# A change to a kernel

A Trainium2 kernel in raw Bass. Each change is traced through the code before it is run; then its result is given, and at the end why.

## The inputs

The reference program's inputs, by name, type and shape:

~~~text
dense_ctx: float32 [2048, 16]
ids: int32 [2048, 32]
tbl_0: float32 [1250, 64]
tbl_1: float32 [1250, 64]
tbl_2: float32 [1250, 64]
tbl_3: float32 [1250, 64]
tbl_4: float32 [125000, 64]
tbl_5: float32 [125000, 64]
tbl_6: float32 [125000, 64]
tbl_7: float32 [1250, 64]
tbl_8: float32 [1250, 64]
tbl_9: float32 [1250, 64]
tbl_10: float32 [12500, 64]
tbl_11: float32 [1250, 64]
tbl_12: float32 [12500, 64]
tbl_13: float32 [1000, 64]
tbl_14: float32 [1000, 64]
tbl_15: float32 [1000, 64]
tbl_16: float32 [12500, 64]
tbl_17: float32 [1250, 64]
tbl_18: float32 [1250, 64]
tbl_19: float32 [1250, 64]
tbl_20: float32 [12500, 64]
tbl_21: float32 [12500, 64]
tbl_22: float32 [1250, 64]
tbl_23: float32 [1000, 64]
tbl_24: float32 [1000, 64]
tbl_25: float32 [1250, 64]
tbl_26: float32 [1000, 64]
tbl_27: float32 [1250, 64]
tbl_28: float32 [12500, 64]
tbl_29: float32 [1000, 64]
tbl_30: float32 [1000, 64]
tbl_31: float32 [1000, 64]
W_top1: float32 [512, 512]
b_top1: float32 [512]
W_top2: float32 [512, 256]
b_top2: float32 [256]
W_top3: float32 [256, 1]
L0_rec_w: float32 [496, 64, 64]
~~~

## The kernel

This version passes the check below.

~~~python
from contextlib import ExitStack
import concourse.bass as bass
import numpy as np
from concourse import mybir
FIELDS, EMBED, BATCH, DENSE = 32, 64, 2048, 16
H1, H2 = 512, 256
P = 128
TB = 512
TILES = BATCH // TB
BLOCKS = TB // P
TWINS = FIELDS // 2
def pair_row(i, j):
    return i * (2 * FIELDS - i - 1) // 2 + j - i - 1
def chunk_order():
    chunks = []
    for i in range(FIELDS - 2, -1, -1):
        chunks += [("twin", i, m) for m in range(i // 2 + 1, TWINS)]
        if i % 4 == 0:
            chunks.append(("odd", i, i // 4))
    return chunks
CHUNKS = chunk_order()
STEP = 4
STEPS = len(CHUNKS) // STEP
UNITS = len(CHUNKS) // 2
SLOTS = 32 // 2
ZBANKS = 4
TWIN_CHUNKS = [c for c in CHUNKS if c[0] == "twin"]
ODD = FIELDS // 4
LAG = 2
WG = 8
WGROUPS = len(TWIN_CHUNKS) // WG
WCOLS = WG * P
MLP = H1 // P + H2 // P + 1
def chunk_pairs(chunk):
    kind, i, m = chunk
    if kind == "twin":
        return [(i, 2 * m), (i, 2 * m + 1)]
    return [(4 * m, 4 * m + 1), (4 * m + 2, 4 * m + 3)]
def z_row(c, half):
    bank, step, group = c // (STEP * SLOTS), c % (STEP * SLOTS) // STEP, c % STEP
    return bank * P + 32 * group + 2 * step + half
def dense_row(d):
    return (ZBANKS - 1) * P + 32 * (d // 4) + 28 + d % 4
GATHER_RING, MOV_RING, W_RING, RAW_RING, PROD_RING = 8, 6, 8, 3, 6
W_AHEAD = 3
def tile_schedule(first):
    group_end = {}
    seen = 0
    for c, chunk in enumerate(CHUNKS):
        if chunk[0] == "twin":
            seen += 1
            if seen % WG == 0:
                group_end[seen // WG - 1] = c // STEP
    def arrives(k):
        return 2.9 * (k + 1) + 2.7
    if first:
        ev = [("W", 0), ("W", 1), ("T", 0), ("W", 2), ("W", 3), ("W", 4), ("T", 1), ("W", 5), ("W", 6), ("T", 2)]
    else:
        ev = [("W", 0), ("W", 1), ("W", 2), ("T", 0), ("R",), ("Z", ZBANKS - 1), ("T", 1), ("M", 0), ("T", 2),
              ("M", 1)]
    next_t, next_m, next_w, clock = 3, 2, 7 if first else W_AHEAD, arrives(2) + 1.5
    for t in range(STEPS):
        lowest = min(i for _, i, _ in CHUNKS[STEP * t:STEP * t + STEP])
        needed = (FIELDS - 1 - lowest) // 2
        while next_t < TWINS and (
                next_t <= needed or first and clock >= arrives(next_t) and next_t <= needed + 1
                or not first and lowest <= (35 if next_t <= 6 else 33) - 2 * next_t):
            if next_t == needed:
                clock = max(clock, arrives(next_t) + 2.2)
            ev.append(("T", next_t))
            next_t += 1
        ev.append(("S", t))
        clock += 1
        while next_w < WGROUPS and (next_w - W_AHEAD < 0 or group_end[next_w - W_AHEAD] <= t if not first else
                                    next_w < W_RING or group_end[next_w - W_RING] <= t - 1):
            ev.append(("W", next_w))
            next_w += 1
        if next_m < MLP:
            ev.append(("M", next_m))
            next_m += 1
        if t == MLP:
            ev.append(("D",))
        if t >= SLOTS and (t - LAG) % SLOTS == SLOTS - 1:
            ev.append(("Z", t // SLOTS - 1))
    return ev
CHUNK_OF_ODD = {m: c for c, (kind, _, m) in enumerate(CHUNKS) if kind == "odd"}
TWIN_INDEX = {c: n for n, c in enumerate(c for c, x in enumerate(CHUNKS) if x[0] == "twin")}
def last_unit_of_source(i):
    mine = [c for c, (kind, a, m) in enumerate(CHUNKS) if a == i or (kind == "odd" and i == 4 * m + 2)]
    return max(mine) // 2
def last_unit_of_group(g):
    return max(c for c, n in TWIN_INDEX.items() if n // WG == g) // 2
def mov_slot(i):
    return (FIELDS - 2 - i) % MOV_RING
def mov_uses(i):
    slot = mov_slot(i)
    per = len(range(slot, FIELDS - 1, MOV_RING))
    return per, (FIELDS - 2 - i) // MOV_RING + 1
def w_uses(g):
    return len(range(g % W_RING, WGROUPS, W_RING)), g // W_RING + 1
def tower_kernel(nc, ids, tables, dense, w_twin, w_odd, w1, b1, w2, b2, w3, out):
    fp32, f32r, i32 = mybir.dt.float32, mybir.dt.float32r, mybir.dt.int32
    ALU, ACT = mybir.AluOpType, mybir.ActivationFunctionType
    w_split = nc.dram_tensor("w_split", (WGROUPS, P, WCOLS), fp32, kind="Internal").ap()
    with ExitStack() as ctx:
        def sb(name, shape, dt=fp32):
            return ctx.enter_context(nc.sbuf_tensor(name, shape, dt))
        def ps(name, shape):
            return ctx.enter_context(nc.psum_tensor(name, shape, fp32))
        def sem(name):
            return ctx.enter_context(nc.semaphore(name))
        ids_sb = sb("ids_sb", [P, BLOCKS * FIELDS], i32)
        rows = sb("rows", [P, GATHER_RING, BLOCKS, P])
        vT = sb("vT", [P, TWINS, TB])
        v_odd = sb("v_odd", [P, 2, TB])
        halves = sb("halves", [P, 2, 2, TB], f32r)
        mov = sb("mov", [P, MOV_RING, 2, TB], f32r)
        w_raw = sb("w_raw", [EMBED, RAW_RING, WCOLS])
        w_ring = sb("w_ring", [P, W_RING, WCOLS], f32r)
        w_odd_raw = sb("w_odd_raw", [P, ODD, 2, EMBED])
        w_odd_sb = sb("w_odd_sb", [P, ODD, 3, EMBED], f32r)
        prod = sb("prod", [P, PROD_RING, 2, TB])
        sel = sb("sel", [P, SLOTS, 32])
        ident = sb("ident", [P, P])
        z_sb = sb("z_sb", [P, ZBANKS, TB])
        h1_sb = sb("h1_sb", [P, H1 // P, TB])
        h2_sb = sb("h2_sb", [P, H2 // P, TB])
        y_sb = sb("y_sb", [1, TB])
        w1_sb = sb("w1_sb", [P, ZBANKS, H1])
        w2_sb = sb("w2_sb", [P, H1 // P, H2])
        w3_sb = sb("w3_sb", [P, H2 // P])
        b1_sb = sb("b1_sb", [P, H1 // P])
        b2_sb = sb("b2_sb", [P, H2 // P])
        proj = [ps(f"proj{n}", [P, 2, TB]) for n in range(2)]
        z_ps = [ps(f"z_ps{n}", [P, TB]) for n in range(2)]
        turn_ps = ps("turn_ps", [P, TB])
        mlp_ps = ps("mlp_ps", [P, TB])
        s_passed = sem("waits_passed")
        s_ids = sem("ids_loaded")
        s_rows = [sem(f"rows_gathered{n}") for n in range(GATHER_RING)]
        s_ident = sem("ident_made")
        s_sel = sem("sel_made")
        s_par = sem("parameters_loaded")
        s_oraw = sem("w_odd_loaded")
        s_ohi = sem("w_odd_hi")
        s_olo = sem("w_odd_split")
        s_raw = [sem(f"w_raw_loaded{n}") for n in range(RAW_RING)]
        s_whi = sem("w_hi")
        s_wsp = sem("w_split_done")
        s_scr = [sem(f"w_stored{n}") for n in range(W_RING)]
        s_w = [sem(f"w_loaded{n}") for n in range(W_RING)]
        s_turn = sem("turned")
        s_vt = sem("vt_written")
        s_hi = sem("e_hi")
        s_lo = sem("e_lo")
        s_mov = [sem(f"mov_loaded{n}") for n in range(MOV_RING)]
        s_vodd = [sem(f"v_odd_loaded{n}") for n in range(2)]
        s_proj = sem("projected")
        s_prod = sem("multiplied")
        s_red = sem("reduced")
        s_z = sem("z_copied")
        s_dense = sem("dense_loaded")
        s_tower = sem("tower_summed")
        s_act = sem("tower_activated")
        s_out = sem("out_stored")
        block = ctx.enter_context(nc.Block())
        def wait(eng, s, tile, per_tile, count):
            value = tile * per_tile + count
            if not isinstance(tile, int) or value > 0:
                eng.wait_ge(s, value)
            if not isinstance(tile, int) and eng in alone:
                eng.sem_inc(s_passed, 1)
        alone = []
        def over_tiles(eng, body):
            body(0)
            with eng.Fori(1, TILES) as tile:
                body(tile)
        @block.gpsimd
        def _(pool):
            alone.append(pool)
            pool.memset(ident[:, :], 0.0).then_inc(s_ident, 1)
            pool.wait_ge(s_ident, 1)
            pool.affine_select(out=ident[:, :], in_=ident[:, :], compare_op=ALU.not_equal, fill=1.0,
                               base=0, pattern=[[-1, P]], channel_multiplier=1).then_inc(s_ident, 1)
            def body(tile):
                for n in range(GATHER_RING):
                    wait(pool, s_rows[n], tile, 2 * 128, 0)
                pool.dma_start(ids_sb[:, :], ids[tile, :, :]).then_inc(s_ids, 16)
                wait(pool, s_ids, tile, 16, 16)
                for k in range(TWINS):
                    wait(pool, s_turn, tile, TWINS, k - GATHER_RING + 1)
                    for blk in range(BLOCKS):
                        for half in range(2):
                            field = 2 * (TWINS - 1 - k) + half
                            at = blk * FIELDS + field
                            pool.indirect_dma_start(
                                rows[:, k % GATHER_RING, blk, half * EMBED:(half + 1) * EMBED], None,
                                tables[field],
                                bass.IndirectOffsetOnAxis(ap=ids_sb[:, at:at + 1], axis=0),
                            ).then_inc(s_rows[k % GATHER_RING], 16)
            over_tiles(pool, body)
        @block.sync
        def _(sp):
            alone.append(sp)
            def load_raw(g):
                if g >= RAW_RING:
                    sp.wait_ge(s_wsp, g - RAW_RING + 1)
                sp.dma_start(w_raw[:, g % RAW_RING, :], w_twin[g, :, :]).then_inc(s_raw[g % RAW_RING], 16)
            def store_split(g):
                sp.wait_ge(s_wsp, g + 1)
                sp.dma_start(w_split[g, :, :], w_ring[:, g % W_RING, :].bitcast(fp32)).then_inc(s_scr[g % W_RING], 16)
            def weights(tile, g):
                if isinstance(tile, int):
                    for n in (range(RAW_RING) if g == 0 else [g + RAW_RING - 1]):
                        if n < WGROUPS:
                            load_raw(n)
                    if g:
                        store_split(g - 1)
                    return
                before = g - W_RING if g >= W_RING else max(range(g % W_RING, WGROUPS, W_RING))
                wait(sp, s_proj, tile, UNITS, last_unit_of_group(before) + 1 - (UNITS if g < W_RING else 0))
                sp.wait_ge(s_scr[g % W_RING], 16 * w_uses(g)[1])
                sp.dma_start(w_ring[:, g % W_RING, :].bitcast(fp32), w_split[g, :, :]).then_inc(s_w[g % W_RING], 16)
            def sources(tile, k):
                m = TWINS - 1 - k
                wait(sp, s_lo, tile, TWINS, k + 1)
                for i in (2 * m + 1, 2 * m):
                    if i == FIELDS - 1:
                        continue
                    before = i + MOV_RING
                    if before <= FIELDS - 2:
                        wait(sp, s_proj, tile, UNITS, last_unit_of_source(before) + 1)
                    else:
                        before = min(x for x in range(FIELDS - 1) if mov_slot(x) == mov_slot(i))
                        wait(sp, s_proj, tile, UNITS, last_unit_of_source(before) + 1 - UNITS)
                    src = halves[(i % 2) * EMBED:(i % 2 + 1) * EMBED, k % 2, :, :].bitcast(fp32)
                    for half in range(2):
                        sp.dma_start(mov[half * EMBED:(half + 1) * EMBED, mov_slot(i), :, :].bitcast(fp32),
                                     src).then_inc(s_mov[mov_slot(i)], 16)
                if m % 2 == 0:
                    g = m // 2
                    wait(sp, s_vt, tile, TWINS, k + 1)
                    if g + 2 < ODD:
                        wait(sp, s_prod, tile, UNITS, CHUNK_OF_ODD[g + 2] // 2 + 1)
                    else:
                        wait(sp, s_prod, tile, UNITS, CHUNK_OF_ODD[g % 2] // 2 + 1 - UNITS)
                    for half in range(2):
                        sp.dma_start(v_odd[half * EMBED:(half + 1) * EMBED, g % 2, :],
                                     vT[EMBED:P, m + half, :]).then_inc(s_vodd[g % 2], 16)
            def dense_rows(tile):
                wait(sp, s_tower, tile, MLP, H1 // P - MLP)
                for q in range(4):
                    sp.dma_start(z_sb[32 * q + 28:32 * q + 32, ZBANKS - 1, :],
                                 dense[tile, 4 * q:4 * q + 4, :]).then_inc(s_dense, 16)
            def result(tile):
                wait(sp, s_act, tile, MLP, 1)
                sp.dma_start(out[tile - 1, :, :], y_sb[:, :]).then_inc(s_out, 16)
            def body(tile):
                first = isinstance(tile, int)
                for ev in tile_schedule(first):
                    if ev[0] == "W":
                        weights(tile, ev[1])
                    elif ev[0] == "T":
                        sources(tile, ev[1])
                    elif ev[0] == "D":
                        dense_rows(tile)
                    elif ev == ("M", MLP - 1) and not first:
                        result(tile)
                if first:
                    store_split(WGROUPS - 1)
            over_tiles(sp, body)
            result(TILES)
            sp.wait_ge(s_out, 16 * TILES + 16)
        @block.scalar
        def _(act):
            for half in range(2):
                act.dma_start(w_odd_raw[half * EMBED:(half + 1) * EMBED, :, :, :], w_odd).then_inc(s_oraw, 16)
            act.sem_inc(s_act, 1)
            act.sem_inc(s_out, 16)
            act.wait_ge(s_oraw, 32)
            act.wait_ge(s_ohi, 1)
            act.activation(w_odd_sb[:, :, 0:3:2, :], w_odd_raw[:, :, :, :], ACT.Copy).then_inc(s_ohi, 1)
            def load_parameters():
                act.dma_start(w1_sb[:, :, :], w1).then_inc(s_par, 16)
                act.dma_start(w2_sb[:, :, :], w2).then_inc(s_par, 16)
                act.dma_start(w3_sb[:, :], w3).then_inc(s_par, 16)
                act.dma_start(b1_sb[:, :], b1).then_inc(s_par, 16)
                act.dma_start(b2_sb[:, :], b2).then_inc(s_par, 16)
            def weights_hi(g):
                act.wait_ge(s_raw[g % RAW_RING], 16 * (g // RAW_RING + 1))
                if g >= W_RING:
                    act.wait_ge(s_proj, last_unit_of_group(g - W_RING) + 1)
                    act.wait_ge(s_scr[g % W_RING], 16 * (g // W_RING))
                act.activation(w_ring[0:EMBED, g % W_RING, :], w_raw[:, g % RAW_RING, :], ACT.Copy).then_inc(s_whi, 1)
            def turned(tile, k):
                m = TWINS - 1 - k
                wait(act, s_turn, tile, TWINS, k + 1)
                if k == 0:
                    wait(act, s_prod, tile, UNITS, 0)
                act.activation(vT[:, m, :], turn_ps[:, :], ACT.Copy).then_inc(s_vt, 1)
                before = m + 2 if k >= 2 else 1 - k
                for i in (2 * before, 2 * before + 1):
                    if i < FIELDS - 1:
                        per, use = mov_uses(i)
                        wait(act, s_mov[mov_slot(i)], tile, 32 * per, 32 * (use if k >= 2 else use - per))
                act.activation(halves[:, k % 2, 0, :], turn_ps[:, :], ACT.Copy).then_inc(s_hi, 1)
            def tower(tile, n, banks):
                mlp_ps = banks[n % len(banks)]
                wait(act, s_tower, tile, MLP, n + 1 - MLP)
                if n < H1 // P:
                    act.activation(h1_sb[:, n, :], mlp_ps[:, :], ACT.Relu,
                                   bias=b1_sb[:, n:n + 1]).then_inc(s_act, 1)
                elif n < MLP - 1:
                    c = n - H1 // P
                    act.activation(h2_sb[:, c, :], mlp_ps[:, :], ACT.Relu,
                                   bias=b2_sb[:, c:c + 1]).then_inc(s_act, 1)
                else:
                    wait(act, s_out, tile, 16, 0)
                    act.activation(y_sb[:, :], mlp_ps[0:1, :], ACT.Copy).then_inc(s_act, 1)
            def z_copy(tile, G):
                wait(act, s_red, tile, STEPS, SLOTS * (G + 1) if G < ZBANKS - 1 else 0)
                if G < ZBANKS - 1:
                    act.activation(z_sb[:, G, :], z_ps[G % 2][:, :], ACT.Copy).then_inc(s_z, 1)
                    return
                for q in range(4):
                    part = slice(32 * q, 32 * q + 28)
                    last = act.activation(z_sb[part, G, :], z_ps[G % 2][part, :], ACT.Copy)
                last.then_inc(s_z, 1)
            def body(tile):
                first = isinstance(tile, int)
                for ev in tile_schedule(first):
                    if ev[0] == "W" and first:
                        weights_hi(ev[1])
                    elif ev[0] == "T":
                        turned(tile, ev[1])
                        if first and ev[1] == TWINS - 1:
                            load_parameters()
                    elif ev[0] == "M" and not first:
                        tower(tile, ev[1], [mlp_ps])
                    elif ev[0] == "Z" and not (first and ev[1] == ZBANKS - 1):
                        z_copy(tile, ev[1])
                if first:
                    act.wait_ge(s_par, 80)
            over_tiles(act, body)
            z_copy(TILES, ZBANKS - 1)
            for n in range(MLP):
                tower(TILES, n, [mlp_ps, turn_ps])
        @block.vector
        def _(dve):
            dve.memset(w_odd_sb[:, :, :, :].bitcast(fp32), 0.0).then_inc(s_ohi, 1)
            dve.memset(sel[:, :, :], 0.0).then_inc(s_sel, 1)
            dve.wait_ge(s_sel, 1)
            flat = sel[:, :, :].rearrange("p s c -> p (s c)")
            for half in range(2):
                last = 34 * (SLOTS - 1) + half
                dve.memset(flat[half * EMBED:(half + 1) * EMBED, half:last + 1:34], 1.0).then_inc(s_sel, 1)
            dve.wait_ge(s_ohi, 2)
            dve.tensor_tensor(w_odd_sb[EMBED:P, :, 0:3:2, :], w_odd_raw[EMBED:P, :, :, :],
                              w_odd_sb[EMBED:P, :, 0:3:2, :].bitcast(fp32), ALU.subtract).then_inc(s_olo, 1)
            def weights_lo(g):
                dve.wait_ge(s_whi, g + 1)
                dve.tensor_tensor(w_ring[EMBED:P, g % W_RING, :], w_raw[:, g % RAW_RING, :],
                                  w_ring[0:EMBED, g % W_RING, :].bitcast(fp32), ALU.subtract).then_inc(s_wsp, 1)
            def lo(tile, k):
                wait(dve, s_vt, tile, TWINS, k + 1)
                wait(dve, s_hi, tile, TWINS, k + 1)
                dve.tensor_tensor(halves[:, k % 2, 1, :], vT[:, TWINS - 1 - k, :],
                                  halves[:, k % 2, 0, :].bitcast(fp32), ALU.subtract).then_inc(s_lo, 1)
            def multiply(tile, u):
                a, b = CHUNKS[2 * u], CHUNKS[2 * u + 1]
                wait(dve, s_proj, tile, UNITS, u + 1)
                before = u - PROD_RING if u >= PROD_RING else max(range(u, UNITS, PROD_RING)) - UNITS
                wait(dve, s_red, tile, STEPS, before // 2 + 1)
                if a[0] == b[0] == "twin" and a[2] < b[2]:
                    dve.tensor_tensor(prod[:, u % PROD_RING, :, :], proj[u % 2][:, :, :],
                                      vT[:, a[2]:b[2] + 1:b[2] - a[2], :], ALU.mult).then_inc(s_prod, 1)
                    return
                for n, (kind, _, m) in enumerate((a, b)):
                    if kind == "odd":
                        wait(dve, s_vodd[m % 2], tile, 32 * ODD // 2, 32 * ((ODD - 1 - m) // 2 + 1))
                    target = vT[:, m, :] if kind == "twin" else v_odd[:, m % 2, :]
                    last = dve.tensor_tensor(prod[:, u % PROD_RING, n, :], proj[u % 2][:, n, :], target, ALU.mult)
                last.then_inc(s_prod, 1)
            def body(tile):
                first = isinstance(tile, int)
                for ev in tile_schedule(first):
                    if ev[0] == "W" and first:
                        weights_lo(ev[1])
                    elif ev[0] == "T":
                        lo(tile, ev[1])
                    elif ev[0] == "S":
                        multiply(tile, 2 * ev[1])
                        multiply(tile, 2 * ev[1] + 1)
            over_tiles(dve, body)
        @block.tensor
        def _(pe):
            pe.wait_ge(s_ident, 2)
            pe.wait_ge(s_sel, 3)
            pe.wait_ge(s_olo, 1)
            def turn(tile, k):
                wait(pe, s_rows[k % GATHER_RING], tile, 2 * 128, 128 * (k // GATHER_RING + 1))
                wait(pe, s_hi, tile, TWINS, k)
                for blk in range(BLOCKS):
                    last = pe.transpose(turn_ps[:, blk * P:(blk + 1) * P],
                                        rows[:, k % GATHER_RING, blk, :], ident[:, :])
                last.then_inc(s_turn, 1)
            def weights_ready(tile, g):
                if isinstance(tile, int):
                    pe.wait_ge(s_wsp, g + 1)
                else:
                    per, use = w_uses(g)
                    wait(pe, s_w[g % W_RING], tile, 16 * per, 16 * (use - per))
            def source_ready(tile, i):
                per, use = mov_uses(i)
                wait(pe, s_mov[mov_slot(i)], tile, 32 * per, 32 * use)
            def project(tile, u):
                wait(pe, s_prod, tile, UNITS, u - 1)
                for n in range(2):
                    c = 2 * u + n
                    kind, i, m = CHUNKS[c]
                    if kind == "twin":
                        w = TWIN_INDEX[c]
                        if w % WG == 0:
                            weights_ready(tile, w // WG)
                        if m == i // 2 + 1:
                            source_ready(tile, i)
                        wt = w_ring[:, (w // WG) % W_RING, (w % WG) * P:(w % WG + 1) * P]
                        parts = [(wt, i)]
                    else:
                        if m == ODD - 1:
                            source_ready(tile, i + 2)
                        wo = w_odd_sb[:, m, :, :].rearrange("p a l -> p (a l)")
                        parts = [(wo[:, 0:P], i), (wo[:, EMBED:EMBED + P], i + 2)]
                    passes = [(wt, src, part) for wt, src in parts for part in range(2)]
                    for x, (wt, src, part) in enumerate(passes):
                        last = pe.matmul(proj[u % 2][:, n, :], lhsT=wt, rhs=mov[:, mov_slot(src), part, :],
                                         start=(x == 0), stop=(x == len(passes) - 1))
                last.then_inc(s_proj, 1)
            def reduce(tile, t, ago=0):
                bank, slot = t // SLOTS, t % SLOTS
                wait(pe, s_prod, tile, UNITS, 2 * t + 2 - ago * UNITS)
                if slot == 0:
                    wait(pe, s_z, tile, ZBANKS, bank - 1)
                for q in range(STEP):
                    last = pe.matmul(z_ps[bank % 2][32 * q:32 * q + 32, :], lhsT=sel[:, slot, :],
                                     rhs=prod[:, (2 * t + q // 2) % PROD_RING, q % 2, :],
                                     start=(slot == 0), stop=(slot == SLOTS - 1 or t == STEPS - 1))
                last.then_inc(s_red, 1)
            def last_reductions(tile):
                for t in range(STEPS - LAG, STEPS):
                    reduce(tile, t, ago=1)
            def tower(tile, n, banks):
                mlp_ps = banks[n % len(banks)]
                if len(banks) > 1 and n == H1 // P + H2 // P:
                    wait(pe, s_act, tile, MLP, n + 1 - MLP)
                wait(pe, s_act, tile, MLP, n + 2 - len(banks) - MLP)
                if n == 0:
                    pe.wait_ge(s_par, 80)
                    wait(pe, s_z, tile, ZBANKS, -1)
                if n < H1 // P:
                    for G in range(ZBANKS):
                        if n == 0 and G == ZBANKS - 1:
                            wait(pe, s_z, tile, ZBANKS, 0)
                            wait(pe, s_dense, tile, 64, 0)
                        last = pe.matmul(mlp_ps[:, :], lhsT=w1_sb[:, G, n * P:(n + 1) * P], rhs=z_sb[:, G, :],
                                         start=(G == 0), stop=(G == ZBANKS - 1))
                elif n < MLP - 1:
                    c = n - H1 // P
                    for G in range(H1 // P):
                        if len(banks) > 1 and c == 0:
                            wait(pe, s_act, tile, MLP, G + 2 - MLP)
                        last = pe.matmul(mlp_ps[:, :], lhsT=w2_sb[:, G, c * P:(c + 1) * P], rhs=h1_sb[:, G, :],
                                         start=(G == 0), stop=(G == H1 // P - 1))
                else:
                    for G in range(H2 // P):
                        last = pe.matmul(mlp_ps[0:1, :], lhsT=w3_sb[:, G:G + 1], rhs=h2_sb[:, G, :],
                                         start=(G == 0), stop=(G == H2 // P - 1))
                last.then_inc(s_tower, 1)
            def body(tile):
                first = isinstance(tile, int)
                for ev in tile_schedule(first):
                    if ev[0] == "T":
                        turn(tile, ev[1])
                    elif ev[0] == "M" and not first:
                        tower(tile, ev[1], [mlp_ps])
                    elif ev[0] == "S":
                        project(tile, 2 * ev[1])
                        if ev[1] >= LAG:
                            reduce(tile, ev[1] - LAG)
                        project(tile, 2 * ev[1] + 1)
                    elif ev[0] == "R" and not first:
                        last_reductions(tile)
            over_tiles(pe, body)
            last_reductions(TILES)
            for n in range(MLP):
                tower(TILES, n, [mlp_ps, turn_ps])
def kernel(**inputs):
    import concourse.bacc as bacc
    from concourse.bass_utils import run_bass_kernel_spmd
    a = {k: np.asarray(v) for k, v in inputs.items()}
    twin_rows = np.array([[pair_row(*p) for p in chunk_pairs(c)] for c in TWIN_CHUNKS])
    odd_rows = np.array([[pair_row(*p) for p in chunk_pairs(CHUNKS[CHUNK_OF_ODD[g]])] for g in range(ODD)])
    z_rows = np.zeros(ZBANKS * P, np.int64)
    for c, chunk in enumerate(CHUNKS):
        for half, p in enumerate(chunk_pairs(chunk)):
            z_rows[z_row(c, half)] = pair_row(*p)
    for d in range(DENSE):
        z_rows[dense_row(d)] = FIELDS * (FIELDS - 1) // 2 + d
    w = a["L0_rec_w"]
    arrays = {
        "ids": a["ids"].reshape(TILES, BLOCKS, P, FIELDS).transpose(0, 2, 1, 3).reshape(TILES, P, BLOCKS * FIELDS),
        "dense": a["dense_ctx"].reshape(TILES, TB, DENSE).transpose(0, 2, 1),
        "w_twin": w[twin_rows].reshape(WGROUPS, WG, 2, EMBED, EMBED).transpose(0, 3, 1, 2, 4)
                  .reshape(WGROUPS, EMBED, WCOLS),
        "w_odd": w[odd_rows].transpose(2, 0, 1, 3),
        "w1": a["W_top1"][z_rows].reshape(ZBANKS, P, H1).transpose(1, 0, 2),
        "b1": a["b_top1"].reshape(H1 // P, P).T,
        "w2": a["W_top2"].reshape(H1 // P, P, H2).transpose(1, 0, 2),
        "b2": a["b_top2"].reshape(H2 // P, P).T,
        "w3": a["W_top3"].reshape(H2 // P, P).T,
    }
    arrays |= {f"tbl_{f}": a[f"tbl_{f}"] for f in range(FIELDS)}
    arrays = {k: np.ascontiguousarray(v) for k, v in arrays.items()}
    nc = bacc.Bacc("TRN2", target_bir_lowering=False, num_devices=1)
    ap = {k: nc.dram_tensor(k, v.shape, mybir.dt.from_np(v.dtype), kind="ExternalInput").ap()
          for k, v in arrays.items()}
    out = nc.dram_tensor("out", (TILES, 1, TB), mybir.dt.float32, kind="ExternalOutput").ap()
    tower_kernel(nc, ap["ids"], [ap[f"tbl_{f}"] for f in range(FIELDS)], ap["dense"], ap["w_twin"], ap["w_odd"],
                 ap["w1"], ap["b1"], ap["w2"], ap["b2"], ap["w3"], out)
    r = run_bass_kernel_spmd(nc, [arrays], core_ids=[0])
    return r.results[0]["out"].reshape(BATCH, 1)
~~~

## The check

Each version is built for the chip and then run in the instruction-level simulator with its race detector on. The run must end, and the outputs must be finite and agree with the reference within bounds. A version can fail by a data race, a semaphore race, a deadlock, NaN or inf, wrong values, a read of memory that it has not written, or a refusal by the build. The simulator fills memory that was never written with NaN and refuses most reads of bytes that still belong to an earlier tile.

## Change 1, to the kernel above

~~~diff
--- before.py
+++ after.py
@@ -29,6 +29,7 @@
 LAG = 2
 WG = 8
 WGROUPS = len(TWIN_CHUNKS) // WG
+SPLITS = WGROUPS // 2
 WCOLS = WG * P
 MLP = H1 // P + H2 // P + 1
 def chunk_pairs(chunk):
@@ -41,7 +42,7 @@
     return bank * P + 32 * group + 2 * step + half
 def dense_row(d):
     return (ZBANKS - 1) * P + 32 * (d // 4) + 28 + d % 4
-GATHER_RING, MOV_RING, W_RING, RAW_RING, PROD_RING = 8, 6, 8, 3, 6
+GATHER_RING, MOV_RING, W_RING, RAW_RING, PROD_RING = 8, 6, 8, 2, 6
 W_AHEAD = 3
 def tile_schedule(first):
     group_end = {}
@@ -54,11 +55,12 @@
     def arrives(k):
         return 2.9 * (k + 1) + 2.7
     if first:
-        ev = [("W", 0), ("W", 1), ("T", 0), ("W", 2), ("W", 3), ("W", 4), ("T", 1), ("W", 5), ("W", 6), ("T", 2)]
+        ev = [("P", 0), ("T", 0), ("Q", 0), ("K", 0), ("K", 1), ("P", 1), ("T", 1), ("Q", 1), ("K", 2), ("K", 3),
+              ("P", 2), ("T", 2), ("Q", 2), ("K", 4), ("K", 5)]
     else:
         ev = [("W", 0), ("W", 1), ("W", 2), ("T", 0), ("R",), ("Z", ZBANKS - 1), ("T", 1), ("M", 0), ("T", 2),
               ("M", 1)]
-    next_t, next_m, next_w, clock = 3, 2, 7 if first else W_AHEAD, arrives(2) + 1.5
+    next_t, next_m, next_w, next_p, begun, clock = 3, 2, W_AHEAD, 3, None, arrives(2) + 1.5
     for t in range(STEPS):
         lowest = min(i for _, i, _ in CHUNKS[STEP * t:STEP * t + STEP])
         needed = (FIELDS - 1 - lowest) // 2
@@ -71,10 +73,16 @@
             next_t += 1
         ev.append(("S", t))
         clock += 1
-        while next_w < WGROUPS and (next_w - W_AHEAD < 0 or group_end[next_w - W_AHEAD] <= t if not first else
-                                    next_w < W_RING or group_end[next_w - W_RING] <= t - 1):
-            ev.append(("W", next_w))
-            next_w += 1
+        if not first:
+            while next_w < WGROUPS and group_end[next_w - W_AHEAD] <= t:
+                ev.append(("W", next_w))
+                next_w += 1
+        elif begun is not None:
+            ev += [("Q", begun), ("K", 2 * begun), ("K", 2 * begun + 1)]
+            begun = None
+        elif next_p < SPLITS and (2 * next_p < W_RING or group_end[2 * next_p + 1 - W_RING] <= t - 1):
+            ev.append(("P", next_p))
+            next_p, begun = next_p + 1, next_p
         if next_m < MLP:
             ev.append(("M", next_m))
             next_m += 1
@@ -115,7 +123,7 @@
         v_odd = sb("v_odd", [P, 2, TB])
         halves = sb("halves", [P, 2, 2, TB], f32r)
         mov = sb("mov", [P, MOV_RING, 2, TB], f32r)
-        w_raw = sb("w_raw", [EMBED, RAW_RING, WCOLS])
+        w_raw = sb("w_raw", [P, RAW_RING, WCOLS])
         w_ring = sb("w_ring", [P, W_RING, WCOLS], f32r)
         w_odd_raw = sb("w_odd_raw", [P, ODD, 2, EMBED])
         w_odd_sb = sb("w_odd_sb", [P, ODD, 3, EMBED], f32r)
@@ -146,6 +154,8 @@
         s_olo = sem("w_odd_split")
         s_raw = [sem(f"w_raw_loaded{n}") for n in range(RAW_RING)]
         s_whi = sem("w_hi")
+        s_wlo = sem("w_lo")
+        s_lomoved = sem("w_lo_moved")
         s_wsp = sem("w_split_done")
         s_scr = [sem(f"w_stored{n}") for n in range(W_RING)]
         s_w = [sem(f"w_loaded{n}") for n in range(W_RING)]
@@ -202,21 +212,15 @@
         @block.sync
         def _(sp):
             alone.append(sp)
-            def load_raw(g):
-                if g >= RAW_RING:
-                    sp.wait_ge(s_wsp, g - RAW_RING + 1)
-                sp.dma_start(w_raw[:, g % RAW_RING, :], w_twin[g, :, :]).then_inc(s_raw[g % RAW_RING], 16)
+            def load_raw(j):
+                if j >= RAW_RING:
+                    sp.wait_ge(s_wsp, j - RAW_RING + 1)
+                sp.dma_start(w_raw[:, j % RAW_RING, :], w_twin[2 * j:2 * j + 2, :, :]
+                             .rearrange("g k c -> (g k) c")).then_inc(s_raw[j % RAW_RING], 16)
             def store_split(g):
-                sp.wait_ge(s_wsp, g + 1)
+                sp.wait_ge(s_wsp, g // 2 + 1)
                 sp.dma_start(w_split[g, :, :], w_ring[:, g % W_RING, :].bitcast(fp32)).then_inc(s_scr[g % W_RING], 16)
             def weights(tile, g):
-                if isinstance(tile, int):
-                    for n in (range(RAW_RING) if g == 0 else [g + RAW_RING - 1]):
-                        if n < WGROUPS:
-                            load_raw(n)
-                    if g:
-                        store_split(g - 1)
-                    return
                 before = g - W_RING if g >= W_RING else max(range(g % W_RING, WGROUPS, W_RING))
                 wait(sp, s_proj, tile, UNITS, last_unit_of_group(before) + 1 - (UNITS if g < W_RING else 0))
                 sp.wait_ge(s_scr[g % W_RING], 16 * w_uses(g)[1])
@@ -258,8 +262,15 @@
             def body(tile):
                 first = isinstance(tile, int)
                 for ev in tile_schedule(first):
-                    if ev[0] == "W":
+                    if ev[0] == "W" and not first:
                         weights(tile, ev[1])
+                    elif ev[0] == "P":
+                        for j in (range(RAW_RING) if ev[1] == 0 else ()):
+                            load_raw(j)
+                    elif ev[0] == "K":
+                        store_split(ev[1])
+                    elif ev[0] == "Q" and ev[1] + RAW_RING < SPLITS:
+                        load_raw(ev[1] + RAW_RING)
                     elif ev[0] == "T":
                         sources(tile, ev[1])
                     elif ev[0] == "D":
@@ -286,12 +297,21 @@
                 act.dma_start(w3_sb[:, :], w3).then_inc(s_par, 16)
                 act.dma_start(b1_sb[:, :], b1).then_inc(s_par, 16)
                 act.dma_start(b2_sb[:, :], b2).then_inc(s_par, 16)
-            def weights_hi(g):
-                act.wait_ge(s_raw[g % RAW_RING], 16 * (g // RAW_RING + 1))
-                if g >= W_RING:
-                    act.wait_ge(s_proj, last_unit_of_group(g - W_RING) + 1)
-                    act.wait_ge(s_scr[g % W_RING], 16 * (g // W_RING))
-                act.activation(w_ring[0:EMBED, g % W_RING, :], w_raw[:, g % RAW_RING, :], ACT.Copy).then_inc(s_whi, 1)
+            def weights_hi(j):
+                even, odd = 2 * j, 2 * j + 1
+                act.wait_ge(s_raw[j % RAW_RING], 16 * (j // RAW_RING + 1))
+                if even >= W_RING:
+                    act.wait_ge(s_proj, last_unit_of_group(odd - W_RING) + 1)
+                    for g in (even, odd):
+                        act.wait_ge(s_scr[g % W_RING], 16 * (g // W_RING))
+                act.activation(w_ring[:, even % W_RING, :], w_raw[:, j % RAW_RING, :], ACT.Copy).then_inc(s_whi, 1)
+            def weights_placed(j):
+                even, odd = 2 * j % W_RING, (2 * j + 1) % W_RING
+                act.wait_ge(s_wlo, j + 1)
+                act.activation(w_ring[EMBED:P, even, :], w_ring[0:EMBED, odd, :].bitcast(fp32),
+                               ACT.Copy).then_inc(s_lomoved, 1)
+                act.wait_ge(s_lomoved, j + 1)
+                act.activation(w_ring[0:EMBED, odd, :], w_raw[EMBED:P, j % RAW_RING, :], ACT.Copy).then_inc(s_wsp, 1)
             def turned(tile, k):
                 m = TWINS - 1 - k
                 wait(act, s_turn, tile, TWINS, k + 1)
@@ -329,8 +349,10 @@
             def body(tile):
                 first = isinstance(tile, int)
                 for ev in tile_schedule(first):
-                    if ev[0] == "W" and first:
+                    if ev[0] == "P":
                         weights_hi(ev[1])
+                    elif ev[0] == "Q":
+                        weights_placed(ev[1])
                     elif ev[0] == "T":
                         turned(tile, ev[1])
                         if first and ev[1] == TWINS - 1:
@@ -357,10 +379,10 @@
             dve.wait_ge(s_ohi, 2)
             dve.tensor_tensor(w_odd_sb[EMBED:P, :, 0:3:2, :], w_odd_raw[EMBED:P, :, :, :],
                               w_odd_sb[EMBED:P, :, 0:3:2, :].bitcast(fp32), ALU.subtract).then_inc(s_olo, 1)
-            def weights_lo(g):
-                dve.wait_ge(s_whi, g + 1)
-                dve.tensor_tensor(w_ring[EMBED:P, g % W_RING, :], w_raw[:, g % RAW_RING, :],
-                                  w_ring[0:EMBED, g % W_RING, :].bitcast(fp32), ALU.subtract).then_inc(s_wsp, 1)
+            def weights_lo(j):
+                dve.wait_ge(s_whi, j + 1)
+                dve.tensor_tensor(w_ring[:, (2 * j + 1) % W_RING, :], w_raw[:, j % RAW_RING, :],
+                                  w_ring[:, 2 * j % W_RING, :].bitcast(fp32), ALU.subtract).then_inc(s_wlo, 1)
             def lo(tile, k):
                 wait(dve, s_vt, tile, TWINS, k + 1)
                 wait(dve, s_hi, tile, TWINS, k + 1)
@@ -384,7 +406,7 @@
             def body(tile):
                 first = isinstance(tile, int)
                 for ev in tile_schedule(first):
-                    if ev[0] == "W" and first:
+                    if ev[0] == "P":
                         weights_lo(ev[1])
                     elif ev[0] == "T":
                         lo(tile, ev[1])
@@ -406,7 +428,7 @@
                 last.then_inc(s_turn, 1)
             def weights_ready(tile, g):
                 if isinstance(tile, int):
-                    pe.wait_ge(s_wsp, g + 1)
+                    pe.wait_ge(s_wsp, g // 2 + 1)
                 else:
                     per, use = w_uses(g)
                     wait(pe, s_w[g % W_RING], tile, 16 * per, 16 * (use - per))
~~~

### Trace

1. Hunks in order.
 - `SPLITS = WGROUPS // 2` is new, and RAW_RING goes from 3 to 2.
 - The first-tile schedule loses "W" and gains "P", "Q" and "K".
 - `w_raw` becomes [P, 2, WCOLS].
 - Semaphores `s_wlo` and `s_lomoved` are added.
 - SP: `load_raw(j)` loads two groups, `store_split(g)` waits on `g // 2 + 1`, `weights` loses its first-tile branch, and the dispatch in `body` changes.
 - ACT: `weights_hi(j)` covers 128 partitions and `weights_placed(j)` is new.
 - DVE: `weights_lo(j)` covers 128 partitions.
 - PE: `weights_ready` waits on `g // 2 + 1`.

2. Sizes. Twin chunks number 2·(1+…+15) = 240 and odd ones 8, so there are 248 chunks, STEPS 62, UNITS 124, WGROUPS 30, SPLITS 15. `w_raw` shrinks from 12 KiB to 8 KiB per partition. The semaphore total is below sixty, and the Trainium skill gives 256 per core.

3. Schedule. P0 to P2, with their Q and K events, stand before the loop. At t=0, 6 < 8 gives P3; at t=1 come Q3, K6 and K7. P4 needs `group_end[1] <= t - 1`. The 16th twin has two odd chunks before it, so c=17 and group_end[1]=4, giving P4 at t=5 and Q4 at t=6. P5 needs group_end[3] = 34 // 4 = 8, so t=9. P14 needs group_end[21], about step 45, so it falls near t=46 with Q14, K28 and K29 one step later. All 15 pairs come out, and "K" therefore covers every group from 0 to 29.

4. Are the split values right? `weights_hi` puts hi(even) in [0:64, even] and hi(odd) in [64:128, even]. `weights_lo` writes raw minus that to slot odd: lo(even) low, lo(odd) high. `weights_placed` copies lo(even) to [64:128, even], then rounds raw(odd) into [0:64, odd]. Final contents are hi over lo in both slots. The overwrite of hi(odd) follows `act.wait_ge(s_wlo, j + 1)`, after DVE read it. The overwrite of lo(even) follows `act.wait_ge(s_lomoved, j + 1)`, after its copy. Values hold.

5. Operand rules. DVE's two SBUF inputs both start at partition 0, so the quadrant hazard for two inputs does not arise. ACT shifts between partitions 0 and 64, each a run of 64; PSUM and GpSimd are not involved. Whether an ACT instruction may start input and output in different quadrants the Trainium skill does not forbid; its operands are each a start address and a pattern. `w_twin[2 * j:2 * j + 2]` flattened as `(g k) c` gives 128 rows of 1024, matching the slot.

6. Is `w_raw` overwritten early? Q0 issues load_raw(2) into slot 0 after s_wsp >= 1. That increment comes from the last ACT read of split 0, and DVE's read is behind s_wlo. In the middle, Q4 loads 6 after s_wsp >= 5. At the end, Q12 loads 14 and Q13 loads nothing. `s_raw[j % 2]` values 16·(j//2+1) match.

7. Is the ring reused early? For j=4, ACT waits for s_proj of group 1's last unit and for `s_scr` of slots 0 and 1 at 16. PE's group 0 is earlier in its order. DVE's write to slot 1 follows s_whi, which follows those waits. PE's read of group 8 waits s_wsp >= 5, which covers hi, lo, moved copy and final hi through the chain.

8. Deadlock? At P4 (after S5) ACT waits on step 4's projections, which need DVE products of steps already earlier in DVE's list. Q4 waits on DVE's P4, after S5 on DVE. K8 waits on Q4 at the same place. Group 8 is first used at c=68, step 17, far later. SP's T waits on units concern ones that come before the first use of what the T loads. No cycle appears.

9. Which stores exist now? The dispatch adds `elif ev[0] == "K": store_split(ev[1])`. The SP hunk ends at `elif ev[0] == "D":` and the next hunk is in ACT, its offset of +11 agreeing with no line removed between. So the tail of SP's `body` remains: `if first: store_split(WGROUPS - 1)`. Formerly the W branch stored g-1, up to 28, and this tail stored 29. Now K29 stores 29 near t=47 and the tail stores 29 again.

10. What orders the two? Both are `sp.dma_start(w_split[29], w_ring[:, 5, :])`. The second waits only `sp.wait_ge(s_wsp, 15)`, already true at K29. A wait on `s_scr[5]` at 64 would order them, but in the first tile only ACT waits on s_scr, for reuse, and group 29 is the last user of slot 5 (its wait there is 48). Between the two stores SP waits on none of s_lo, s_proj, s_prod or s_tower. The Trainium skill says of DMAs that nothing orders writes except the completion semaphore, even on one queue. So two DMA writes to the same DRAM bytes are unordered; equal data does not order them.

11. Consequences in tile 1. `s_scr[5]` receives 16·5 = 80, but `weights(tile, 29)` waits `16 * w_uses(g)[1]` = 64. That wait alone does not cover the duplicate. At the end of tile 0, increments from the two stores can mix in reaching 64, as the skill warns for two DMAs sharing one semaphore. The duplicate also reads ring slot 5, which W5 in tile 1 refills after only s_scr[5] >= 16 and s_proj; this source read against a later write on the same queue existed already for the single tail store, so the write-write pair is the new thing.

12. Weighing. The split arithmetic, rings and schedule close. The leftover tail store is certain on every schedule: a second write of w_split[29] with no wait on the first, met at the end of tile 0, before the wait of 64 in tile 1. The two stores write equal data and values would be right, so only a detector that goes by ordering sees it. A data race is forecast first, with some chance that same-queue stores are treated as ordered.

Verdict before the run: it fails with a data race (chance of passing: 30 in 100).

### Result

The version failed with a data race.

~~~text
RaceCondition: Single-core race (core 0)
WRITE(w_split) without proper synchronization with prior op WRITE(w_split) that updates w_stored5 to 64, but this WRITE only waited on w_stored5 >= 48. Both are SDMA packets (numbered per (queue, engine) ring, over the whole run, in the order their producers registered them): prior is packets on HWDGE queue of SP (qSPDynamicHW) engines 0,1,2,3,4,5,6,7,8,9,10,11,12,13,14,15 (#126 on engine 0); current is packets on HWDGE queue of SP (qSPDynamicHW) engines 0,1,2,3,4,5,6,7,8,9,10,11,12,13,14,15 (#127 on engine 0): same ring (engine 0), but no packet from #126 up to (not including) #127 carries DM [cut]
Prior Instruction I-1159 :  SP DMACopy wait:S[w_split_done]>=15 out=[dt.float32@w_split_set+3801088:[[1024, 128], [1, 1024]]] in=[dt.float32@w_ring_set+5120:[[8192, 128], [1, 1024]]] queue=qSPDynamicHW mode=Copy oob_is_err=True cce_op=AluOpType.bypass single_packet=False ant_dge_precooked=True  update:S[w_stored5]+=16
Current Instruction I-1161 :  SP DMACopy wait:S[w_split_done]>=15 out=[dt.float32@w_split_set+3801088:[[1024, 128], [1, 1024]]] in=[dt.float32@w_ring_set+5120:[[8192, 128], [1, 1024]]] queue=qSPDynamicHW mode=Copy oob_is_err=True cce_op=AluOpType.bypass single_packet=False ant_dge_precooked=True  update:S[w_stored5]+=16
~~~

## Trying a fix

Steps 9 and 10 found this fault: I-1159 is K29's store and I-1161 the tail `store_split(WGROUPS - 1)`, both on `w_split` at 3801088. The prior raises `w_stored5` to 64; the current waited only for 48. The repair removes the tail, since K29 already stores group 29.

~~~diff
--- before.py
+++ after.py
@@ -278,6 +278,4 @@
                     elif ev == ("M", MLP - 1) and not first:
                         result(tile)
-                if first:
-                    store_split(WGROUPS - 1)
             over_tiles(sp, body)
             result(TILES)
~~~

Each group from 0 to 29 is then stored once, and `w_stored5` ends at 16·4 = 64, the count that tile 1 waits for before it reloads group 29. The patch adds no wait, and the waits on `w_stored5` ask for at most 64, so it brings no deadlock. What remains is a fault in the later tiles that the first report hid, though their waits are unchanged and the counts of every slot agree with `w_uses`. A pass is likely. Chance of passing: 88 in 100.

The patched version passed the check.

The pass confirms that the tail store was the fault in this check; the patched version was not run on a chip. The patch cures it: each group is stored once, no order is added, and every part of the change stays, with nothing given up. The mismatch of step 11, a reload that waits for 64 of 80 increments, goes with it. The code shows no other place to mend.

## Why change 1 failed

The deciding rule comes from the Trainium skill's page on DMA: two DMA writes are not ordered by sharing a queue or a ring, so the second has to be ordered after the first one's completion.

In the first kernel the W branch stored g - 1, so 28 was its last, and the tail was the only store of 29.

On a chip (not run) the reported pair writes identical bytes in either order, so it does no damage itself. The extra 16 increments do take the count past the reload's wait of 64, though the reload comes much later, in the next tile.

The trace in hindsight. The forecast was right. Step 9 decided it by inferring from the hunk offsets that the tail store survived, and step 10 named the pair, its slot and the missing wait on 64. Both steps hold. Step 9 rested on lines that the diff leaves out but the first kernel prints.

Step 12's doubt, that same-queue stores might be treated as ordered, is settled for this checker: it rejects them on one ring.

Steps 4 to 8 agree with the patched version, which keeps that code unchanged and passes; step 5's cross-partition ACT copy stays unproven on a chip.

To carry over. When a refactor moves a per-iteration action from "one behind" to "current", check that the drain call after the loop is removed, or the last item is done twice. Where two DMAs write the same bytes, order the second after a wait on the first one's full count, even on one queue; the wait may stand on another engine if the second DMA is ordered after it.
